# A change to a kernel

A Trainium2 kernel in raw Bass. Each change is traced through the code before it is run; then its result is given, and at the end why.

## The inputs

From the reference program:

~~~python
kernel_name = 'mk_seq_preln_d2_jaxref_r8_7530a3'
~~~

The reference program's inputs, by name, type and shape:

~~~text
L0_attn_h: float32 [4, 1024, 128]
L0_attn_Wqvk: float32 [128, 384]
L0_attn_Wo: float32 [128, 128]
L0_ffn_router_w: float32 [128, 8]
L0_ffn_gate_proj: float32 [8, 128, 352]
L0_ffn_up_proj: float32 [8, 128, 352]
L0_ffn_down_proj: float32 [8, 352, 128]
L1_attn_w_q: float32 [128, 128]
L1_attn_w_k: float32 [128, 32]
L1_attn_w_v: float32 [128, 32]
L1_attn_w_o: float32 [128, 128]
L1_attn_g: float32 [128]
L1_ffn_W1: float32 [128, 512]
L1_ffn_b1: float32 [512]
L1_ffn_quantum_phases: float32 [512]
L1_ffn_quantum_weights_real: float32 [512]
L1_ffn_quantum_weights_imag: float32 [512]
L1_ffn_W2: float32 [512, 128]
L1_ffn_b2: float32 [128]
~~~

## The kernel

This version passes the check below. Parts that the changes do not touch are left out, as marked.

~~~python
from contextlib import ExitStack
import numpy as np
# ... lines 3 to 8 stand in the diff
AX = mybir.AxisListType.X
P = 128
B, S, D = 4, 1024, 128
H, HD, KV = 16, 8, 4
T = B * S // P
GT = 4
NG = T // GT
GW = GT * P
# ... lines 17 to 20 left out
LN_EPS = 1e-5
RMS_EPS = float(np.finfo(np.float32).eps)
# ... lines 23 to 31 stand in the diff
TWO_PI = 2.0 * np.pi
C1 = 6.28125
# ... lines 34 to 40 stand in the diff
        self.eng, self.sem, self.start, self.n, self.own_wait = eng, sem, 0, 0, own_wait
    def done(self, ins):
        self.n += 1
        ins.then_inc(self.sem, 1)
        self.eng.wait_ge(self.sem, self.start + self.n)
        if self.own_wait:
            self.eng.nop(nofuse=True)
    def loop(self, turn, each):
        self.first = self.start + self.n
        self.start, self.n = self.first + turn * each, 0
# ... lines 51 to 53 left out
class Heads:
    def __init__(self, causal, letters):
        self.causal = causal
# ... lines 57 to 66 left out
    def keys(self, i):
        return P * (i + 1) if self.causal else S
    def order(self, letters):
        out, count, borrowed = [], dict.fromkeys("abpmsctn", 0), []
        for at, letter in enumerate(letters):
# ... lines 72 to 87 left out
            else:
                kind = {"n": "ON", "s": "MC"}[letter]
# ... lines 90 to 97 left out
EARLY = {
    "tensor": [{1: (0, 0), 3: (0, 1), 6: (0, 2), 8: (0, 3)}, {1: (0, 0), 3: (0, 1), 6: (0, 2), 7: (1, 0), 9: (1, 1)}],
    "vector": [{0: (0, 0), 3: (0, 1), 5: (0, 2), 8: (0, 3)}, {0: (0, 0), 3: (0, 1), 5: (0, 2), 6: (1, 0), 9: (1, 1), 11: (1, 2)}],
# ... lines 101 to 111 stand in the diff
    with ExitStack() as ctx:
        def sb(name, shape, dt=F32):
            return ctx.enter_context(nc.sbuf_tensor(name, shape, dt))
        def sem(name):
            return ctx.enter_context(nc.semaphore(name))
# ... lines 117 to 143 stand in the diff
        wg = sb("wg", [P, E, F0])
        wu = sb("wu", [P, E, F0])
        wd = sb("wd", [P, len(FCH), E, D])
        wq1 = sb("wq1", [P, D])
        wk1 = sb("wk1", [P, KV * HD])
        wv1 = sb("wv1", [P, KV * HD])
# ... lines 150 to 173 left out
        tokens = sb("tokens", [P, GT, D])
        tokens2 = sb("tokens2", [P, GT, D])
# ... lines 176 to 184 stand in the diff
        rb = sb("rb", [P, GT, E])
        rc = sb("rc", [P, GT, E])
# ... lines 187 to 195 left out
        cos_th = sb("cos_th", [P, FC])
        coef = sb("coef", [P, FC])
# ... lines 198 to 203 stand in the diff
            return 2 * (unit % 2)
# ... lines 205 to 218 stand in the diff
            s[l]["parts_written"] = [sem(f"parts_written{l}_{half}") for half in range(2)]
        loaded = [[sem(f"loaded{l}_{k}") for k in range(SLOTS)] for l in range(2)]
        pre = {n: sem("pre_" + n) for n in
               ("attn_staged", "a_turned", "a_ready", "wo_out", "stats", "rstd", "normed", "turned", "h_ready",
                "logits", "shifted", "exped", "ranked", "weights")}
        moe = {n: sem("moe_" + n) for n in ("gate", "up", "silu", "mul", "down", "acc")}
        ff = {n: sem("ff_" + n) for n in
              ("attn_staged", "a_turned", "a_ready", "wo_out", "added", "stats", "rstd", "normed", "turned", "h_ready",
               "hidden", "arg", "hid", "turns", "reduced", "sine", "mixed", "relu", "y_out", "y_ready", "stored")}
        theta = {n: sem("theta_" + n) for n in ("reduced", "sines")}
# ... lines 229 to 235 left out
            (b2r[:, :], b2.rearrange("(a d) -> a d", a=1).broadcast_to([P, D])), (ropeT[:, :], rope),
        ]
# ... lines 238 to 245 stand in the diff
        def _(sp):
            for b in range(B):
                tiles = slice(b * BT, (b + 1) * BT)
                sp.dma_start(x[:, tiles, :], x_dram[:, tiles, :]).then_inc(x_in[b], 16)
            for semaphore in starting:
                sp.sem_inc(semaphore, 1)
            sp.sem_inc(ff["y_out"], FC)
# ... lines 253 to 274 stand in the diff
                for q in range(2):
                    load(0, q)
                sp.wait_ge(sl["v_taken"], NG + AT_ONE)
                for half in range(2):
                    sp.wait_ge(sl["parts_written"][half], 32 * (NG // 2))
                load(0, 2)
                negmax_rows(0, 0)
                def batch(b, final):
                    for q in range(4):
                        g = 4 * b + q
                        if q == 0 or not final:
                            sp.wait_ge(sl["o_turned"], 2 * g + AT_ONE)
                            load(b if q == 0 else b + 1, (q + 3) % 4)
                        if q < 3 or not final:
                            negmax_rows((q + 1) % 4, g + 1)
                with sp.Fori(0, B - 1) as b:
                    batch(b, False)
                batch(B - 1, True)
            with sp.Fori(0, NG) as u:
                sp.wait_ge(ff["y_ready"], u + 1 + AT_ONE)
                sp.dma_start(out_dram[:, bass.ts(u, GT), :], y[:, :, :]).then_inc(ff["stored"], 16)
            sp.wait_ge(ff["stored"], 16 * NG + AT_ONE)
        @block.gpsimd
# ... lines 298 to 317 stand in the diff
                apart(pool)
                own.done(pool.tensor_scalar(rtmp[:, :], mv[:, :, 1], LN_EPS, 1.0, ALU.add, ALU.mult))
                pool.tensor_tensor(rstd[:, :], rtmp[:, :], power[:, :], ALU.pow).then_inc(done, 1)
            def inverse_of_batches():
                for b in range(B):
                    pool.wait_ge(s[0]["stats_ready"], b + 1)
                    apart(pool)
                    tiles = slice(b * BT, (b + 1) * BT)
                    own.done(pool.tensor_scalar(rtmp_b[:, tiles], mv_all[:, tiles, 1], LN_EPS, 1.0, ALU.add, ALU.mult))
                    own.done(pool.tensor_tensor(rstd_all[:, tiles], rtmp_b[:, tiles], power_b[:, :], ALU.pow))
                    pool.sem_inc(rstd_first if b == 0 else s[0]["rstd_ready"], 1)
            def inverse_rms(u):
# ... lines 330 to 338 left out
                own.done(pool.tensor_tensor(rstd_all[:, bass.ts(u, GT)], rms[:, :], rtmp1[:, :], ALU.mult))
                pool.sem_inc(s[1]["rstd_ready"], 1)
            def write_parts(l):
                sl = s[l]
                rows_k = P if l == 0 else KV * HD
                with pool.Fori(0, NG // 2) as v:
                    for half in range(2):
                        u = 2 * v + half
                        pool.wait_ge(sl["split_done"], 2 * u + 2 + AT_ONE)
                        pool.dma_start(q_parts[l][:, :, bass.ts(u, GW)].rearrange("c p n -> p c n"),
# ... lines 349 to 355 stand in the diff
            inverse(pre["stats"], pre["rstd"], 0)
            with pool.Fori(0, NG - 1) as u:
# ... lines 358 to 363 left out
            def turn_counts(u, c):
                pool.wait_ge(ff["arg"], FC * u + c + 1 + AT_ONE)
                apart(pool)
                own.done(pool.tensor_scalar(turns[:, c, :], arg[:, c, :], 1.0, ROUND, ALU.mult, ALU.add))
                pool.tensor_scalar(turns[:, c, :], turns[:, c, :], -ROUND, 1.0,
                                   ALU.add, ALU.mult).then_inc(ff["turns"], 1)
            def add_b2(u):
                pool.wait_ge(ff["stored"], 16 * u + AT_ONE)
# ... lines 372 to 393 left out
        def _(pe):
            def turn(src, bank, done):
                for k in range(GT):
                    last = pe.transpose(ps[:, bank, k * P:(k + 1) * P], src[:, k, :], ident[:, :])
                last.then_inc(done, 1)
            def project(l):
                sl = s[l]
                if l == 0:
                    wq, wv, wk = (wqvk[:, n * D:(n + 1) * D] for n in range(3))
# ... lines 403 to 409 stand in the diff
                def projected(u, half):
                    h, bank = (hT, aT)[half], 4 * half
                    pe.wait_ge(sl["h_ready"], u + 1)
                    if not isinstance(u, int) or u >= 2:
                        pe.wait_ge(read, 2 * u - 2 + AT_ONE)
                        pe.wait_ge(sl["v_taken"], u - 1 + AT_ONE)
                    pe.matmul(ps[:, bank + 1, :], wq, h[:, :], start=True, stop=True).then_inc(sl["q_out"], 1)
                    pe.matmul(ps[0:rk, bank + 2, :], wk, h[:, :], start=True, stop=True).then_inc(sl["k_out"], 1)
# ... lines 418 to 432 left out
                pe.wait_ge(read, 2 * NG - 2 + AT_ONE)
                pe.wait_ge(sl["v_taken"], NG - 1 + AT_ONE)
            def attention(l):
                sl, hd = s[l], LAYERS[l]
                G, nB = hd.G, 4 * hd.G
                rows = HD + 1
# ... lines 439 to 456 stand in the diff
                        if kind == "ON":
                            pe.wait_ge(sl["attn_done"], 2 * g + h + 1 + AT_ONE)
                        else:
                            pe.wait_ge(sl["negmaxT_ready"], g + 2)
                def free(k, g):
# ... lines 462 to 464 left out
                    pe.wait_ge(sl["max_done"], n - 1)
                def pass_b(g, q, m, j):
                    i = 4 * m + j
                    n = nB * g + i
                    h, t = hd.groups[m]
# ... lines 470 to 482 stand in the diff
                    c = hd.cols(m)
                    if t == 0:
                        pe.wait_ge(sl["o_copied"], 2 * g + h + AT_ONE)
                    for j in range(4):
                        n = nB * g + 4 * m + j
                        pe.wait_ge(sl["exp_done"], n + 4)
                        kj = j if l == 0 else 0
                        last = pe.matmul(ps[32 * j:32 * j + rows, PV_BANK, c:HALF],
                                         V[:, q, t, kj * rows:(kj + 1) * rows],
                                         probs[:, (4 * m + j) % PR, c:HALF],
                                         start=(t == 0), stop=(m == hd.last_of_half[h]), skip_group_check=True)
# ... lines 494 to 501 stand in the diff
                    for k in range(4):
                        last = pe.transpose(ps[:, bank, k * P:(k + 1) * P], oT[:, k * P:(k + 1) * P], ident[:, :])
                    last.then_inc(sl["o_turned"], 1)
                def quad_loaded(b, q):
                    pe.wait_ge(loaded[l][q], 16 * QUAD_LOADS * (b + 1))
                quad_loaded(0, 0)
                for n in range(32):
                    pass_a(0, 0, n // 8, n % 8)
                quad_loaded(0, 1)
                for n in range(8):
                    if n == 2:
                        pe.wait_ge(sl["max_done"], 32 + 2)
# ... lines 514 to 516 left out
                    pass_a(1, 1, 0, n)
                def batch(b, final):
# ... lines 519 to 525 stand in the diff
                            elif ev[0] == "A":
                                k = ev[1]
                                if k == 0:
                                    for kind, h in hd.readers[32]:
                                        assert kind == "ON"
                                        pe.wait_ge(sl["attn_done"], 2 * g + h - 1 + AT_ONE)
                                if more_1:
                                    borrowed(k, g)
                                if k < 24 and more_1:
                                    pass_a(g + 1, (q + 1) % 4, 1 + k // 8, k % 8)
                                if k >= 24 and more_2:
                                    if k == 24:
                                        quad_loaded(b + (q >= 2), (q + 2) % 4)
                                    pass_a(g + 2, (q + 2) % 4, 0, k % 8)
                            elif ev[0] == "PV":
                                pv(g, q, ev[1])
                                if final and q == 3 and ev[1] in EARLY["tensor"][l]:
                                    pe.wait_ge(sl["max_done"], 32 * NQ)
                                    (prepare, ff_prepare)[l](*EARLY["tensor"][l][ev[1]], early=True)
                            elif ev[0] == "MT" and more_1:
                                free(ev[2], g)
                                pe.wait_ge(sl["attn_done"], 2 * g + ev[3] + AT_ONE)
                                negmax_turn(g + 1, turn_bank(ev[2]))
                            elif ev[0] == "OT":
                                free(ev[2], g)
# ... lines 551 to 557 stand in the diff
                batch(B - 1, True)
                pe.wait_ge(sl["attn_done"], 2 * NQ + AT_ONE)
            def prepare(u, stage, early=False):
                first, second = (1, 3) if early else (6, 7)
                if stage == 0:
                    pe.wait_ge(pre["attn_staged"], u + 1)
                    pe.wait_ge(pre["h_ready"], u)
                    turn(tokens, first, pre["a_turned"])
# ... lines 566 to 581 left out
            def gate_up(u, e):
                for c, (f, w) in enumerate(FCH):
                    n = 3 * (E * u + e) + c
                    par = (3 * e + c) % 2
# ... lines 586 to 610 left out
            def ff_prepare(u, stage, early=False):
                first, second, third = (1, 3, 1) if early else (0, 1, 7)
# ... lines 613 to 635 left out
            def ff_out(u, c):
                pe.wait_ge(ff["relu"], FC * u + c + 1)
                if c == 0:
                    pe.wait_ge(ff["y_ready"], u + AT_ONE)
# ... lines 640 to 643 left out
            def feed_forward(u, before=True, now=True, following=True, more=True):
# ... lines 645 to 659 left out
                if before:
                    ff_out(u - 1, 2)
# ... lines 662 to 668 stand in the diff
            attention(0)
            with pe.Fori(0, NG - 1) as u:
# ... lines 671 to 675 left out
            with pe.Fori(0, NG - 3) as v:
# ... lines 677 to 681 left out
        def _(act):
            act.dma_start(wqvk[:, :], Wqvk).then_inc(wqvk_in, 16)
            for dst, src in weights:
                act.dma_start(dst, src).then_inc(w_in, 16)
# ... lines 686 to 688 left out
            def project(l):
                sl = s[l]
                nh = H if l == 0 else KV
                rows = (P, P if l == 0 else KV * HD)
                def input_of(u, half):
# ... lines 694 to 697 left out
                    if l == 0:
                        act.activation(h[:, :], ps[:, 4 * half, :], ACT.Copy).then_inc(sl["h_ready"], 1)
# ... lines 700 to 702 left out
                def body(v, half, more):
# ... lines 704 to 706 left out
                    for n in range(2):
                        r = rows[n]
                        if l == 0:
                            act.wait_ge(sl[("q_out", "k_out")[n]], u + 1)
                            src = ps[0:r, 4 * half + 1 + n, :]
# ... lines 712 to 728 stand in the diff
                    input_of(half, half)
                for half in range(2):
                    body(0, half, True)
                with act.Fori(0, NG // 2 - 2) as v:
# ... lines 733 to 736 left out
            def attention(l):
                sl, hd = s[l], LAYERS[l]
                G, nB = hd.G, 4 * hd.G
# ... lines 740 to 747 stand in the diff
                    for q in range(4):
                        g = 4 * b + q
                        for ev in hd.events:
                            if ev[0] == "B":
                                m, j = ev[1], ev[2]
                                n = nB * g + 4 * m + j
                                c = hd.cols(m)
                                act.wait_ge(sl["scoresT"], n + 1)
                                if j == 0:
                                    act.wait_ge(sl["pv_done"], G * g + m + 1)
                                act.activation(probs[:, (4 * m + j) % PR, c:HALF], ps[:, B_BANKS[(4 * m + j) % 3], c:HALF],
                                               ACT.Exp, scale=SCALE).then_inc(sl["exp_done"], 1)
                            elif ev[0] == "OC":
                                act.wait_ge(sl["pv_done"], G * g + hd.last_of_half[ev[1]] + 3)
                                act.activation(oT[:, :], ps[:, PV_BANK, :], ACT.Copy)\
                                    .then_inc(sl["o_copied"], 1)
                            elif ev[0] == "PV" and final and q == 3 and ev[1] in EARLY["scalar"][l]:
                                (prepare, ff_prepare)[l](*EARLY["scalar"][l][ev[1]], early=True)
                            elif ev[0] == "MC" and not (final and q == 3):
                                negmax_copy(g + 1, turn_bank(ev[2]))
# ... lines 768 to 770 left out
            def prepare(u, stage, early=False):
                first = 1 if early else 6
                if stage == 0:
                    act.wait_ge(pre["a_turned"], u + 1)
                    act.activation(aT[:, :], ps[:, first, :], ACT.Copy).then_inc(pre["a_ready"], 1)
                elif stage == 2:
# ... lines 777 to 779 left out
                    act.activation(hT_all[:, bass.ts(u, GW)], ps[:, first, :], ACT.Copy).then_inc(pre["h_ready"], 1)
# ... lines 781 to 783 left out
            def experts(u, more):
                for e in range(E):
                    for c, (f, w) in enumerate(FCH):
                        n = 3 * (E * u + e) + c
                        par = (3 * e + c) % 2
                        act.wait_ge(moe["gate"], n + 1)
                        act.wait_ge(moe["mul"], n + 1)
                        act.activation(gated[0:w, par, :], ps[0:w, par, :], ACT.Silu).then_inc(moe["silu"], 1)
# ... lines 792 to 797 left out
            def ff_prepare(u, stage, early=False):
                first, third = (1, 1) if early else (0, 7)
                if stage == 0:
                    act.wait_ge(ff["a_turned"], u + 1 + AT_ONE)
                    act.activation(aT[:, :], ps[:, first, :], ACT.Copy).then_inc(ff["a_ready"], 1)
# ... lines 803 to 809 stand in the diff
                experts(u, True)
            experts(NG - 1, False)
# ... lines 812 to 845 left out
            with act.Fori(0, NG - 3) as v:
# ... lines 847 to 849 left out
            feed_forward(NG, now=False, following=False, more=False)
        @block.vector
# ... lines 852 to 858 stand in the diff
            def reduce_angle(dst, src):
                own.done(dve.tensor_scalar(tc1[:, :], src, 1.0 / TWO_PI, ROUND, ALU.mult, ALU.add))
                own.done(dve.tensor_scalar(tc1[:, :], tc1[:, :], ROUND, None, ALU.subtract))
                own.done(dve.scalar_tensor_tensor(tc2[:, :], tc1[:, :], -C1, src, ALU.mult, ALU.add))
                own.done(dve.scalar_tensor_tensor(tc2[:, :], tc1[:, :], -C2, tc2[:, :], ALU.mult, ALU.add))
# ... lines 864 to 887 left out
            def normalise(u, rstd_ready, dst, done):
                dve.wait_ge(rstd_ready, u + 1)
# ... lines 890 to 893 left out
            def project(l):
                sl = s[l]
                rows = (P, P if l == 0 else KV * HD)
# ... lines 897 to 907 left out
                def norm(u):
                    if l == 1:
                        dve.wait_ge(sl["rstd_ready"], u + 1 + AT_ONE)
# ... lines 911 to 914 left out
                    for k in range(GT):
                        last = dve.tensor_scalar(tokens[:, k, :], x[:, u * GT + k, :], mv_all[:, u * GT + k, 0:1],
                                                 rstd_all[:, bass.ds(u * GT + k, 1)], ALU.subtract, ALU.mult)
                    last.then_inc(sl["normed"], 1)
                def body(u, half, more):
                    src = [ps[0:rows[n], 4 * half + 1 + n, :] for n in range(2)]
# ... lines 921 to 941 stand in the diff
                norm(0)
                norm(1)
                if l == 0:
                    dve.wait_ge(sl["rstd_ready"], B - 1 + AT_ONE)
                with dve.Fori(0, NG // 2 - 1) as v:
# ... lines 947 to 950 left out
            def attention(l):
                sl, hd = s[l], LAYERS[l]
# ... lines 953 to 971 stand in the diff
                    own.done(dve.reciprocal(rden[:, :, :], o[:, :, :, HD]))
                    dst = attn[:, bass.ds(8 * b + 4 * h, 4), :]
                    dst = dst.rearrange("p k (a c i) -> p k a c i", a=4, c=4)
                    dst = dst[:, :, q, :, :] if l == 0 else dst[:, :, :, q, :]
                    dve.tensor_tensor(dst, o[:, :, :, 0:HD], rden[:, :, :].unsqueeze(3).broadcast_to([P, 4, 4, HD]),
                                      ALU.mult).then_inc(sl["attn_done"], 1)
# ... lines 978 to 982 left out
                def batch(b, final):
                    for q in range(4):
                        g = 4 * b + q
                        more_1, more_2 = not (final and q == 3), not (final and q >= 2)
                        for ev in hd.events:
                            if ev[0] == "A":
                                k = ev[1]
                                if k < 24 and more_1:
                                    row_max(g + 1, 1 + k // 8, k % 8, (q + 1) % 2)
                                if k >= 24 and more_2:
                                    row_max(g + 2, 0, k % 8, q % 2)
                                if k == 23 and more_1:
                                    negmax_split(g + 1, (q + 1) % 2)
                            elif ev[0] == "PV" and final and q == 3 and ev[1] in EARLY["vector"][l]:
                                dve.wait_ge(sl["attn_done"], 2 * 4 + AT_ONE)
# ... lines 998 to 1004 stand in the diff
                own.end_loop(B - 1, per)
                batch(B - 1, True)
            def over_e(a):
                return a.unsqueeze(2).broadcast_to([P, GT, E])
            def prepare(u, stage, early=False):
                second = 3 if early else 7
                if stage == 0:
                    dve.tensor_copy(tokens[:, :, :], attn[:, bass.ts(u, GT), :]).then_inc(pre["attn_staged"], 1)
# ... lines 1013 to 1020 left out
                elif stage == 3:
# ... lines 1022 to 1024 left out
                    dve.tensor_tensor(ra[:, :, :], lg, over_e(r1[:, :]), ALU.subtract).then_inc(pre["shifted"], 1)
# ... lines 1026 to 1046 left out
            def multiply(u, e):
                for c, (f, w) in enumerate(FCH):
                    n = 3 * (E * u + e) + c
                    par = (3 * e + c) % 2
                    if c == 0 and e:
                        dve.wait_ge(moe["down"], E * u + e - 1 + AT_ONE)
# ... lines 1053 to 1056 left out
            def accumulate(u, e):
                n = E * u + e
                dve.wait_ge(moe["down"], n + 1 + AT_ONE)
# ... lines 1060 to 1067 left out
            def statistics_rms(u):
                dve.wait_ge(s[1]["rstd_ready"], u + AT_ONE)
# ... lines 1070 to 1078 left out
                dve.tensor_copy(mv_all[:, bass.ts(u, GT), :], mv1[:, :, :]).then_inc(s[1]["stats_ready"], 1)
# ... lines 1080 to 1096 left out
            def ff_prepare(u, stage, early=False):
                second = 3 if early else 1
                if stage == 0:
                    dve.wait_ge(ff["a_turned"], u + AT_ONE)
                    dve.tensor_copy(tokens[:, :, :], attn[:, bass.ts(u, GT), :]).then_inc(ff["attn_staged"], 1)
# ... lines 1102 to 1113 left out
            dve.wait_ge(s[0]["attn_done"], 2 * NQ + AT_ONE)
# ... lines 1115 to 1123 left out
            dve.wait_ge(s[1]["attn_done"], 2 * NQ + AT_ONE)
# ... lines 1125 to 1164 left out
def rope_table():
# ... lines 1166 to 1170 left out
    return np.ascontiguousarray(np.tile(factor.T, (H, 1)), dtype=np.float32)
# ... lines 1172 to 1187 left out
~~~

## The check

Each version is built for the chip and then run in the instruction-level simulator with its race detector on. The run must end, and the outputs must be finite and agree with the reference within bounds. A version can fail by a data race, a semaphore race, a deadlock, NaN or inf, wrong values, a read of memory that it has not written, or a refusal by the build. The simulator fills memory that was never written with NaN and refuses most reads of bytes that still belong to an earlier tile.

## Change 1, to the kernel above

~~~diff
--- before.py
+++ after.py
@@ -3,6 +3,7 @@
 import concourse.bass as bass
 from concourse import mybir
 F32 = mybir.dt.float32
+F32R = mybir.dt.float32r
 BF16 = mybir.dt.bfloat16
 ALU = mybir.AluOpType
 ACT = mybir.ActivationFunctionType
@@ -23,9 +24,11 @@
 SCALE = 1.0 / float(np.sqrt(D))
 MASKED = -1e30
 NQ = B * 4
-SPL = 3
-CROSS = SPL * SPL * HD
+SPL = 2
+ROWS = SPL * SPL * HD
+CROSS = ROWS + 1
 KROWS = CROSS + SPL
+LANE = 64
 SLOTS = 4
 PR = 8
 HALF = 512
@@ -34,7 +37,6 @@
 C2 = float(TWO_PI - C1)
 ROUND = 12582912.0
 PI_IN = 3.1415925
-TWO_ONES = float(np.uint32(0x3F803F80).view(np.float32))
 AT_ONE = 1
 class Chain:
     def __init__(self, eng, sem, own_wait=False):
@@ -101,11 +103,11 @@
     "scalar": [{2: (0, 0), 7: (0, 2), 9: (0, 3)}, {2: (0, 0), 7: (0, 1), 8: (1, 0)}],
 }
 LAYERS = [Heads(True, ORDERS[0]), Heads(False, ORDERS[1])]
-QUAD_LOADS = 2 * SPL * SPL + 1
+QUAD_LOADS = 4 * SPL * SPL + 1
 def build(nc, h_in, Wqvk, Wo0, router_w, gate_proj, up_proj, down_proj, w_q, w_k, w_v, w_o, g_rms,
           W1, b1, phases, w_real, w_imag, W2, b2, rope, out):
-    q_parts = [nc.dram_tensor(f"q_parts{l}", (SPL, P, B * S), BF16, kind="Internal").ap() for l in range(2)]
-    k_parts = [nc.dram_tensor(f"k_parts{l}", (SPL, r, B * S), BF16, kind="Internal").ap()
+    q_parts = [nc.dram_tensor(f"q_parts{l}", (SPL, P, B * S), F32, kind="Internal").ap() for l in range(2)]
+    k_parts = [nc.dram_tensor(f"k_parts{l}", (SPL, r, B * S), F32, kind="Internal").ap()
                for l, r in enumerate((P, KV * HD))]
     x_dram = h_in.rearrange("b (t p) d -> p (b t) d", p=P)
     out_dram = out.rearrange("b (t p) d -> p (b t) d", p=P)
@@ -117,27 +119,28 @@
         x = sb("x", [P, T, D])
         attn = sb("attn", [P, T, D])
         v1 = sb("v1", [P, T, H * (HD + 1)])
-        Q = sb("Q", [P, SLOTS, 4, S], BF16)
-        K = sb("K", [P, SLOTS, 4, S], BF16)
+        half_at = (nc.sbuf_base + 31) // 32 * 32
+        spare = sb("spare", [P, SLOTS * 2 * S])
+        spare_k = sb("spare_k", [P, SLOTS * 2 * S])
+        Q = nc.alloc_sbuf_tensor_at("Q", [P, SLOTS, 2, S], F32R, offset=half_at)
+        K = nc.alloc_sbuf_tensor_at("K", [P, SLOTS, 2, S], F32R, offset=half_at + SLOTS * 2 * S * 4)
         V = sb("V", [P, SLOTS, 8, 4 * (HD + 1)])
         probs = sb("probs", [P, PR, HALF])
         oT = sb("oT", [P, HALF])
         rowmax = sb("rowmax", [P, 2, 32])
-        negmax = sb("negmax", [P, SPL, 32], BF16)
-        negrest = sb("negrest", [P, 32])
-        negmaxT = sb("negmaxT", [SPL * 32, P], BF16)
+        negmax_w = sb("negmax_w", [P, P])
+        negmax = negmax_w[:, 0:SPL * 32].rearrange("p (a c n) -> p a c n", a=2, c=SPL)
+        negmaxT = sb("negmaxT", [SPL * 32, P])
         rden = sb("rden", [P, 4, 4])
-        spare = Q[:, :, :, :].rearrange("p s j n -> p (s j n)").bitcast(F32)
         hT_all = spare[:, 0:B * S]
         acts = spare[:, B * S:B * S + 6 * GW].rearrange("p (a c n) -> p a c n", a=2, c=len(FCH))
         gated = spare[:, B * S + 6 * GW:B * S + 8 * GW].rearrange("p (a n) -> p a n", a=2)
         act1 = spare[:, B * S:B * S + FC * GW].rearrange("p (c n) -> p c n", c=FC)
-        spare_k = K[:, :, :, :].rearrange("p s j n -> p (s j n)").bitcast(F32)
         hid, arg, turns = (spare_k[:, n * FC * GW:(n + 1) * FC * GW].rearrange("p (c n) -> p c n", c=FC)
                            for n in range(3))
         ident = sb("ident", [P, P])
-        identb = sb("identb", [P, P], BF16)
-        causal = sb("causal", [P, P], BF16)
+        identb = sb("identb", [P, 2, P], BF16)
+        causal = sb("causal", [P, 2, P], BF16)
         wqvk = sb("wqvk", [P, 3 * D])
         wo0 = sb("wo0", [P, D])
         wr = sb("wr", [P, E])
@@ -176,9 +179,7 @@
         hT = sb("hT", [P, GW])
         aT = sb("aT", [P, GW])
         qk32 = probs[:, 0:2, :]
-        rest = probs[:, 2:4, :]
-        parts = spare[:, B * S:B * S + 2 * SPL * GW].bitcast(BF16)\
-            .rearrange("p (two a c n) -> p two a c n", two=2, a=2, c=SPL)
+        parts = spare[:, B * S:B * S + 4 * SPL * GW].rearrange("p (two a c n) -> p two a c n", two=2, a=2, c=SPL)
         ew = sb("ew", [P, T, E])
         lower = sb("lower", [P, E, E])
         ra = sb("ra", [P, GT, E])
@@ -198,6 +199,10 @@
         argb = sb("argb", [P, FC])
         y = sb("y", [P, GT, D])
         ps = ctx.enter_context(nc.psum_tensor("ps", [P, 8, 512], F32))
+        def column(j, i):
+            return 16 * (j % 2) + 8 * (j // 2) + i
+        def lane(j, rows):
+            return slice(LANE * (j % 2), LANE * (j % 2) + rows)
         def score_a(n):
             return ps[:, 2 * n:2 * n + 2, :].rearrange("p b n -> p (b n)")
         def turn_bank(unit):
@@ -205,14 +210,14 @@
         PV_BANK, B_BANKS = 6, (4, 5, 7)
         x_in = [sem(f"x_in{b}") for b in range(B)]
         wqvk_in, w_in = sem("wqvk_in"), sem("w_in")
-        consts, k_ones = sem("consts"), sem("k_ones")
+        consts, k_ones, pads = sem("consts"), sem("k_ones"), sem("pads")
         rstd_first = sem("rstd_first")
         vec, pool_own = sem("vector_own"), sem("gpsimd_own")
         names = ("normed", "turned", "h_ready", "stats_ready", "rstd_ready", "q_out", "k_out", "v_out",
-                 "qk_sb", "v_taken", "hi_done", "rest_done", "mid_done", "split_done", "scores", "max_done",
+                 "qk_sb", "v_taken", "hi_done", "split_done", "scores", "max_done",
                  "negmax_ready", "negmaxT_psum", "negmaxT_ready", "negmax_rows", "scoresT", "exp_done", "pv_done",
                  "o_copied", "o_turned", "attn_done")
-        from_one = ("rstd_ready", "qk_sb", "v_taken", "rest_done", "split_done", "o_copied", "o_turned",
+        from_one = ("rstd_ready", "qk_sb", "v_taken", "split_done", "o_copied", "o_turned",
                     "attn_done")
         s = [{n: sem(f"{n}{l}") for n in names} for l in range(2)]
         for l in range(2):
@@ -238,8 +243,8 @@
         starting = [s[l][n] for l in range(2) for n in from_one] + [moe["down"]] + \
             [ff[n] for n in ("arg", "y_ready", "a_turned", "stored")]
         block = ctx.enter_context(nc.Block())
-        def ones_rows(a, b):
-            return K[64:96, a:b, :, :].rearrange("p s j n -> p (s j n)").bitcast(F32)
+        def slots(tile, a, b):
+            return tile[:, a * 2 * S:b * 2 * S]
         def apart(eng):
             eng.nop(nofuse=True)
         @block.sync
@@ -253,22 +258,33 @@
             for l in range(2):
                 sl = s[l]
                 def load(b, q):
-                    for a in range(SPL):
-                        heads = q_parts[l][a, :, bass.ts(b, S)].rearrange("(h i) n -> i h n", i=HD)
-                        heads = heads[:, 4 * q:4 * q + 4, :] if l == 0 else heads[:, q:H:KV, :]
-                        for r in range(SPL):
-                            row = (a * SPL + r) * HD
-                            sp.dma_start(Q[row:row + HD, q, :, :], heads).then_inc(loaded[l][q], 16)
-                            keys = k_parts[l][r, :, bass.ts(b, S)].rearrange("(h i) n -> i h n", i=HD)
-                            keys = keys[:, 4 * q:4 * q + 4, :] if l == 0 else keys[:, q:q + 1, :]
-                            sp.dma_start(K[row:row + HD, q, 0:keys.shape[1], :], keys).then_inc(loaded[l][q], 16)
+                    for par in range(2):
+                        for a in range(SPL):
+                            heads = q_parts[l][a, :, bass.ts(b, S)].rearrange("(h i) n -> i h n", i=HD)
+                            heads = heads[:, 4 * q + par:4 * q + 4:2, :] if l == 0 else heads[:, q + KV * par:H:2 * KV, :]
+                            for r in range(SPL):
+                                row = LANE * par + (a * SPL + r) * HD
+                                sp.dma_start(Q[row:row + HD, q, :, :].bitcast(F32), heads).then_inc(loaded[l][q], 16)
+                                keys = k_parts[l][r, :, bass.ts(b, S)].rearrange("(h i) n -> i h n", i=HD)
+                                keys = keys[:, 4 * q + par:4 * q + 4:2, :] if l == 0 else keys[:, q:q + 1, :]
+                                sp.dma_start(K[row:row + HD, q, 0:keys.shape[1], :].bitcast(F32), keys)\
+                                    .then_inc(loaded[l][q], 16)
                     w = (HD + 1) * (4 if l == 0 else 1)
                     sp.dma_start(V[:, q, :, 0:w], v1[:, bass.ts(b, 8), w * q:w * q + w]).then_inc(loaded[l][q], 16)
                 def negmax_rows(q, g):
                     sp.wait_ge(sl["negmaxT_ready"], g + 1)
-                    sp.dma_start(Q[CROSS:KROWS, q, :, :].rearrange("c j (i n) -> c (j i) n", n=P),
-                                 negmaxT[:, :]).then_inc(sl["negmax_rows"], 16)
-                sp.wait_ge(k_ones, 2)
+                    for par in range(2):
+                        rows = Q[LANE * par + CROSS:LANE * par + KROWS, q, :, :].bitcast(F32)
+                        sp.dma_start(rows.rearrange("c j (i n) -> c (j i) n", n=P),
+                                     negmaxT[32 * par:32 * par + 32, :]).then_inc(sl["negmax_rows"], 16)
+                if l == 0:
+                    sp.wait_ge(k_ones, 3)
+                    for par in range(2):
+                        row = LANE * par + ROWS
+                        for a in (0, 2):
+                            sp.dma_start(slots(spare_k, a, a + 2)[row:row + 1, :], slots(spare, 0, 2)[row:row + 1, :])\
+                                .then_inc(pads, 16)
+                    sp.wait_ge(pads, 64)
                 sp.wait_ge(sl["v_taken"], 2 + AT_ONE)
                 for half in range(2):
                     sp.wait_ge(sl["parts_written"][half], 32)
@@ -298,20 +314,24 @@
         def _(pool):
             own = Chain(pool, pool_own, own_wait=True)
             own.done(pool.memset(ident[:, :], 0.0))
-            own.done(pool.memset(identb[:, :], 0.0))
-            own.done(pool.memset(causal[:, :], 0.0))
+            own.done(pool.memset(negmax_w[:, :], 0.0))
+            own.done(pool.memset(identb[:, :, :], 0.0))
+            own.done(pool.memset(causal[:, :, :], 0.0))
             own.done(pool.memset(lower[:, :, :], 0.0))
             own.done(pool.memset(power[:, :], -0.5))
             own.done(pool.memset(power_b[:, :], -0.5))
-            for m in (ident, identb):
-                pool.affine_select(out=m[:, :], in_=m[:, :], compare_op=ALU.not_equal, fill=1.0, base=0,
-                                   pattern=[[-1, P]], channel_multiplier=1).then_inc(consts, 1)
-            pool.affine_select(out=causal[:, :], in_=causal[:, :], compare_op=ALU.is_ge, fill=MASKED, base=0,
-                               pattern=[[-1, P]], channel_multiplier=1).then_inc(consts, 1)
+            own.done(pool.affine_select(out=ident[:, :], in_=ident[:, :], compare_op=ALU.not_equal, fill=1.0, base=0,
+                                        pattern=[[-1, P]], channel_multiplier=1))
+            for par in range(2):
+                rows = slice(LANE * par, LANE * par + LANE)
+                own.done(pool.affine_select(out=identb[rows, :, :], in_=identb[rows, :, :], compare_op=ALU.not_equal,
+                                            fill=1.0, base=0, pattern=[[LANE, 2], [-1, P]], channel_multiplier=1))
+                own.done(pool.affine_select(out=causal[rows, :, :], in_=causal[rows, :, :], compare_op=ALU.is_ge,
+                                            fill=MASKED, base=0, pattern=[[LANE, 2], [-1, P]], channel_multiplier=1))
             pool.affine_select(out=lower[:, :, :], in_=lower[:, :, :], compare_op=ALU.is_ge, fill=1.0, base=0,
                                pattern=[[-1, E], [1, E]], channel_multiplier=0).then_inc(consts, 1)
             pool.memset(v1[:, :, HD::HD + 1], 1.0).then_inc(consts, 1)
-            pool.wait_ge(consts, 5)
+            pool.wait_ge(consts, 2)
             apart(pool)
             def inverse(ready, done, u):
                 pool.wait_ge(ready, u + 1)
@@ -349,7 +369,7 @@
                                        parts[:, half, 0, :, :]).then_inc(sl["parts_written"][half], 16)
                         pool.dma_start(k_parts[l][:, :, bass.ts(u, GW)].rearrange("c p n -> p c n"),
                                        parts[0:rows_k, half, 1, :, :]).then_inc(sl["parts_written"][half], 16)
-            own.done(pool.memset(ones_rows(0, 2), TWO_ONES))
+            own.done(pool.memset(slots(spare_k, 0, 2), 1.0))
             pool.sem_inc(k_ones, 1)
             inverse_of_batches()
             write_parts(0)
@@ -403,7 +423,7 @@
                     rk, wd_v = P, D
                 else:
                     wq, wk, wv, rk, wd_v = wq1[:, :], wk1[:, :], wv1[:, :], KV * HD, KV * HD
-                read = sl["rest_done"] if l == 0 else sl["qk_sb"]
+                read = sl["split_done"] if l == 0 else sl["qk_sb"]
                 def turned(u, half):
                     pe.wait_ge(sl["normed"], u + 1)
                     turn(tokens, 4 * half, sl["turned"])
@@ -439,18 +459,19 @@
                 def pass_a(quad, slot, j, i):
                     n = 32 * quad + 8 * j + i
                     buf = score_a(i % 2)
-                    kj = j if l == 0 else 0
+                    kj = j // 2 if l == 0 else 0
                     if not isinstance(n, int) or n >= 2:
                         pe.wait_ge(sl["max_done"], n - 1)
                     w = hd.keys(i)
                     for c in range(0, w, 512):
                         e = min(c + 512, w)
                         diag = hd.causal and e == w
-                        last = pe.matmul(buf[:, c:e], Q[0:CROSS, slot, j, i * P:(i + 1) * P],
-                                         K[0:CROSS, slot, kj, c:e], start=True, stop=not diag)
+                        last = pe.matmul(buf[:, c:e], Q[lane(j, CROSS), slot, j // 2, i * P:(i + 1) * P],
+                                         K[lane(j, CROSS), slot, kj, c:e], start=True, stop=not diag)
                         if diag:
-                            last = pe.matmul(buf[:, w - P:w], identb[:, :], causal[:, :],
-                                             start=False, stop=True)
+                            for part in range(2):
+                                last = pe.matmul(buf[:, w - P:w], identb[lane(j, LANE), part, :],
+                                                 causal[lane(j, LANE), part, :], start=False, stop=part == 1)
                     last.then_inc(sl["scores"], 1)
                 def borrowed(k, g):
                     for kind, h in hd.readers[k]:
@@ -470,13 +491,15 @@
                     c = hd.cols(m)
                     bank = B_BANKS[i % 3]
                     pe.wait_ge(sl["exp_done"], n + 1 if i or nB % 3 == 0 else n + 3)
-                    kj = j if l == 0 else 0
+                    kj = j // 2 if l == 0 else 0
                     diag = hd.diagonal(m)
-                    last = pe.matmul(ps[:, bank, c:HALF], K[0:KROWS, q, kj, t * P:(t + 1) * P],
-                                     Q[0:KROWS, q, j, h * HALF + c:(h + 1) * HALF], start=True, stop=not diag)
+                    last = pe.matmul(ps[:, bank, c:HALF], K[lane(j, KROWS), q, kj, t * P:(t + 1) * P],
+                                     Q[lane(j, KROWS), q, j // 2, h * HALF + c:(h + 1) * HALF],
+                                     start=True, stop=not diag)
                     if diag:
-                        last = pe.matmul(ps[:, bank, c:c + P], causal[:, :], identb[:, :],
-                                         start=False, stop=True)
+                        for part in range(2):
+                            last = pe.matmul(ps[:, bank, c:c + P], causal[lane(j, LANE), part, :],
+                                             identb[lane(j, LANE), part, :], start=False, stop=part == 1)
                     last.then_inc(sl["scoresT"], 1)
                 def pv(g, q, m):
                     h, t = hd.groups[m]
@@ -494,8 +517,7 @@
                     last.then_inc(sl["pv_done"], 1)
                 def negmax_turn(g, bank):
                     pe.wait_ge(sl["negmax_ready"], g + 1)
-                    pe.transpose(ps[0:SPL * 32, bank, 0:P // 2].bitcast(BF16),
-                                 negmax[:, :, :].rearrange("p c n -> p (c n)"), identb[:, :])\
+                    pe.transpose(ps[:, bank, 0:P], negmax_w[:, :], ident[:, :])\
                         .then_inc(sl["negmaxT_psum"], 1)
                 def out_turn(g, h, bank):
                     pe.wait_ge(sl["o_copied"], 2 * g + h + 1 + AT_ONE)
@@ -519,7 +541,7 @@
                     for q in range(4):
                         g = 4 * b + q
                         more_1, more_2 = not (final and q == 3), not (final and q >= 2)
-                        pe.wait_ge(sl["negmax_rows"], 16 * (g + 1))
+                        pe.wait_ge(sl["negmax_rows"], 32 * (g + 1))
                         for ev in hd.events:
                             if ev[0] == "B":
                                 pass_b(g, q, ev[1], ev[2])
@@ -551,7 +573,7 @@
                                 pe.wait_ge(sl["attn_done"], 2 * g + ev[1] + AT_ONE)
                                 pe.wait_ge(sl["negmaxT_ready"], g + 1 + (ev[3] if more_1 else 0))
                                 out_turn(g, ev[1], turn_bank(ev[2]))
-                pe.wait_ge(sl["rest_done"] if l == 0 else sl["qk_sb"], 2 * NG + AT_ONE)
+                pe.wait_ge(sl["split_done"] if l == 0 else sl["qk_sb"], 2 * NG + AT_ONE)
                 pe.wait_ge(sl["v_taken"], NG + AT_ONE)
                 with pe.Fori(0, B - 1) as b:
                     batch(b, False)
@@ -662,7 +684,7 @@
                     ff_out(u - 1, 3)
                 if now:
                     ff_out(u, 0)
-            pe.wait_ge(consts, 5)
+            pe.wait_ge(consts, 2)
             pe.wait_ge(wqvk_in, 16)
             project(0)
             pe.wait_ge(w_in, 16 * len(weights))
@@ -712,17 +734,13 @@
                         else:
                             act.wait_ge(sl["qk_sb"], 2 * u + n + 1 + AT_ONE)
                             src = qk32[0:r, n, :]
-                        act.activation(parts[0:r, half, n, 0, :], src, ACT.Copy).then_inc(sl["hi_done"], 1)
+                        act.activation(parts[0:r, half, n, 0, :].bitcast(F32R), src, ACT.Copy)\
+                            .then_inc(sl["hi_done"], 1)
                     act.wait_ge(sl["v_out"], u + 1)
                     act.activation(v1[:, bass.ts(u, GT), 0:nh * (HD + 1)]
                                    .rearrange("p t (h i) -> p t h i", i=HD + 1)[:, :, :, 0:HD],
                                    ps[:, 4 * half + 3, 0:GT * nh * HD].rearrange("p (t h i) -> p t h i", t=GT, i=HD),
                                    ACT.Copy).then_inc(sl["v_taken"], 1)
-                    for n in range(2):
-                        r = rows[n]
-                        act.wait_ge(sl["rest_done"], 2 * u + n + 1 + AT_ONE)
-                        act.activation(parts[0:r, half, n, 1, :], rest[0:r, n, :], ACT.Copy)\
-                            .then_inc(sl["mid_done"], 1)
                     if more:
                         input_of(u + 2, half)
                 for half in range(2):
@@ -740,8 +758,8 @@
                 def negmax_copy(g, bank):
                     act.wait_ge(sl["negmaxT_psum"], g + 1)
                     if not isinstance(g, int) or g > 0:
-                        act.wait_ge(sl["negmax_rows"], 16 * g)
-                    act.activation(negmaxT[:, :], ps[0:SPL * 32, bank, 0:P // 2].bitcast(BF16),
+                        act.wait_ge(sl["negmax_rows"], 32 * g)
+                    act.activation(negmaxT[:, :], ps[0:SPL * 32, bank, 0:P],
                                    ACT.Copy).then_inc(sl["negmaxT_ready"], 1)
                 negmax_copy(0, turn_bank(1))
                 def batch(b, final):
@@ -803,7 +821,7 @@
                 else:
                     act.wait_ge(ff["turned"], u + 1)
                     act.activation(hT_all[:, bass.ts(u, GW)], ps[:, third, :], ACT.Copy).then_inc(ff["h_ready"], 1)
-            act.wait_ge(consts, 5)
+            act.wait_ge(consts, 2)
             project(0)
             attention(0)
             with act.Fori(0, NG - 1) as u:
@@ -852,7 +870,8 @@
         def _(dve):
             own = Chain(dve, vec)
             dve.sem_inc(moe["mul"], 2)
-            dve.memset(ones_rows(2, 4), TWO_ONES).then_inc(k_ones, 1)
+            dve.memset(slots(spare_k, 2, 4), 1.0).then_inc(k_ones, 1)
+            dve.memset(slots(spare, 0, 2), 0.0).then_inc(k_ones, 1)
             dve.sem_inc(moe["acc"], 2)
             for l in range(2):
                 dve.sem_inc(s[l]["pv_done"], 2)
@@ -921,21 +940,16 @@
                     if l == 1:
                         for n, out_sem in enumerate(("q_out", "k_out")):
                             dve.wait_ge(sl[out_sem], u + 1)
-                            dve.wait_ge(sl["rest_done"], 2 * u + AT_ONE)
+                            dve.wait_ge(sl["split_done"], 2 * u + AT_ONE)
                             dve.tensor_tensor(qk32[0:rows[n], n, :], src[n], ropeT[0:rows[n], half * GW:(half + 1) * GW],
                                               ALU.mult).then_inc(sl["qk_sb"], 1)
                             src[n] = qk32[0:rows[n], n, :]
                     if more:
                         norm(u + 2)
-                    dve.wait_ge(sl["split_done"], 2 * u + AT_ONE)
                     for n in range(2):
                         dve.wait_ge(sl["hi_done"], 2 * u + n + 1)
-                        dve.tensor_tensor(rest[0:rows[n], n, :], src[n], parts[0:rows[n], half, n, 0, :], ALU.subtract)\
-                            .then_inc(sl["rest_done"], 1)
-                    for n in range(2):
-                        dve.wait_ge(sl["mid_done"], 2 * u + n + 1)
-                        dve.tensor_tensor(parts[0:rows[n], half, n, 2, :], rest[0:rows[n], n, :],
-                                          parts[0:rows[n], half, n, 1, :], ALU.subtract).then_inc(sl["split_done"], 1)
+                        dve.tensor_tensor(parts[0:rows[n], half, n, 1, :], src[n], parts[0:rows[n], half, n, 0, :],
+                                          ALU.subtract).then_inc(sl["split_done"], 1)
                 if l == 0:
                     for b in range(B):
                         statistics_of_batch(b)
@@ -953,19 +967,16 @@
                 def row_max(quad, j, i, par):
                     n = 32 * quad + 8 * j + i
                     dve.wait_ge(sl["scores"], n + 1)
-                    dve.tensor_reduce(rowmax[:, par, 8 * j + i:8 * j + i + 1], score_a(i % 2)[:, 0:hd.keys(i)],
+                    dve.tensor_reduce(rowmax[:, par, column(j, i):column(j, i) + 1], score_a(i % 2)[:, 0:hd.keys(i)],
                                       AX, ALU.max).then_inc(sl["max_done"], 1)
                 def negmax_split(g, par):
                     dve.wait_ge(sl["max_done"], 32 * g + 32)
                     if not isinstance(g, int) or g > 0:
                         dve.wait_ge(sl["negmaxT_psum"], g)
-                    mx = rowmax[:, par, :]
-                    own.done(dve.tensor_scalar(negmax[:, 0, :], mx, -1.0, None, ALU.mult))
-                    own.done(dve.scalar_tensor_tensor(negrest[:, :], mx, -1.0, negmax[:, 0, :],
-                                                      ALU.mult, ALU.subtract))
-                    own.done(dve.tensor_copy(negmax[:, 1, :], negrest[:, :]))
-                    dve.tensor_tensor(negmax[:, 2, :], negrest[:, :], negmax[:, 1, :], ALU.subtract)\
-                        .then_inc(sl["negmax_ready"], 1)
+                    mx = rowmax[:, par, :].rearrange("p (a n) -> p a n", a=2)
+                    own.done(dve.tensor_scalar(negmax[:, :, 0, :].bitcast(F32R), mx, -1.0, None, ALU.mult))
+                    dve.scalar_tensor_tensor(negmax[:, :, 1, :], mx, -1.0, negmax[:, :, 0, :],
+                                             ALU.mult, ALU.subtract).then_inc(sl["negmax_ready"], 1)
                 def normalise_out(g, b, q, h, bank):
                     dve.wait_ge(sl["o_turned"], 2 * g + h + 1 + AT_ONE)
                     o = ps[:, bank, :].rearrange("p (k j c) -> p k j c", k=4, c=32)
@@ -998,7 +1009,7 @@
                                 (prepare, ff_prepare)[l](*EARLY["vector"][l][ev[1]], early=True)
                             elif ev[0] == "ON":
                                 normalise_out(g, b, q, ev[1], turn_bank(ev[2]))
-                per = 4 * (3 + 2)
+                per = 4 * (1 + 2)
                 with dve.Fori(0, B - 1) as b:
                     own.loop(b, per)
                     batch(b, False)
~~~

### Trace

1. Hunks in order.
- Constants: F32R added; SPL 3→2, ROWS=32, CROSS=33, KROWS=35, LANE=64, QUAD_LOADS=17.
- DRAM parts become F32.
- Q and K become F32R tensors placed over `spare` and `spare_k`. `negmax_w` is [128,128]. `identb` and `causal` gain a dimension of 2.
- `parts` is F32, and `rest` goes.
- `column` and `lane` helpers arrive, and semaphore `pads`; `rest_done` and `mid_done` go.
- SP loads by parity, sends two negmax rows per lane, and fills a pad row.
- Pool builds the masks per lane; `consts` counts 2.
- PE reads lanes; the negmax turn becomes a full fp32 transpose.
- ACT writes hi as F32R and its mid copy goes.
- DVE writes lo directly, negmax split takes two operations, `per` becomes 12.

2. Does the overlay match? `spare` holds 4*2*1024 = 8192 fp32 = 32768 bytes. `half_at` is `sbuf_base` rounded up to 32, taken directly before `spare`. Q is 4*2*1024*4 = 32768 bytes at `half_at`, and K starts 32768 later, where `spare_k` starts. One slot is 8192 bytes, 2048 fp32 columns. The old bf16 slot was 4*1024*2 = 8192 bytes, so every region of `hT_all`, `acts`, `act1` and `hid` meets the same slots as before. Small tiles grow by under 1 KiB; the total cannot be formed from the printed lines.

3. Is each load counted? Per parity and per `a`, two values of `r` with two DMAs: 2*2*2*2 = 16, plus V gives 17 = 4*4+1. Layer 0, q=1, par=1 takes heads 5, 7 into indices 0, 1, which are j=1, 3, as `j // 2` and `lane(j)` expect. Layer 1, q=1, par=1: `q + KV * par:H:2 * KV` gives 5, 13, the old j=1 and j=3. Keys in layer 1 go to index 0 and `kj` is 0. The Trainium skill's DMA page says a float32r destination always casts and a cast needs GpSimd; the `.bitcast(F32)` on both destinations avoids that on the SP queue.

4. Which rows does a cross product read? Q rows 0..32 and 64..96, with parts in 0..31 and 64..95. Rows 32 and 96 are extra. K there begins as 1.0, then SP copies zeros from `slots(spare, 0, 2)` into slots 0-1 and 2-3 at rows 32 and 96: 4 DMAs, 64, and `sp.wait_ge(pads, 64)` stands before the first load. `k_ones` reaches 1 from Pool plus 2 from DVE = 3, and SP waits for 3. K contributes zero there provided Q's byte is finite.

5. Is Q row 32 finite in every slot? Slots 0-1 are columns 0..4095, zeroed by DVE. Slots 2-3 are columns 4096..8191, and the zero memset does not touch them. `parts` spans `4*SPL*GW` = 4096 columns from 4096, exactly those. In layer 0 both n have 128 rows, both halves and both c are written, so rows 32 and 96 are finite. `load(0, 2)` waits for the full `parts_written`, and PE waits `loaded`, so the writes precede the read. In layer 1 the bytes hold finite leftovers or activations, while K's zero rows are not rewritten by loads (rows 0..31, 64..95).

6. Are K rows 33, 34, 97, 98 one? The memsets cover all partitions of all four slots, and pads touch only 32 and 96. The expert stage uses `spare`, not `spare_k`, so the ones last until layer 1.

7. Does the negmax reach the right row? `column(3, 5)` = 16+8+5 = 29. `negmax` has 2*2*16 = 64 columns; a=1, n=13, so hi is column 45 and lo 61. After the turn, rows 32..63 go to Q rows 97..98, c-major, with (j i) = 16 blocks; 13 is index 1, i=5, which is j=3. Correct. The transpose also reads columns 64..127 of `negmax_w`, zeroed by Pool before `consts`. PE waits `consts` 2 and DVE reaches the split only through PE's scores, so the memset is ordered before the DVE write.

8. Could `negmax_rows` be met early? Each g adds 32. SP sends g+1 only after `negmaxT_ready` g+2, and ACT writes that copy after `negmax_rows` reaches 32*(g+1). Only one pair is therefore in flight, and PE's 32*(g+1) means both DMAs landed.

9. Project, u=0: ACT writes parts hi for n=0, 1 and increments `hi_done`; DVE waits 1, then 2, and writes lo. u=2: PE waits `split_done` 3, two splits of u=0 plus the starting one, before reusing banks 1 and 2. ACT's read of those banks preceded `hi_done`, on which the split waited. u=7 is half 1, banks 5..7; pass A's banks 0..2 are released by `2 * NG - 2 + AT_ONE` = 15, and bank 3 by the `v_taken` wait behind it. The DVE write to lo of the same half has lost its direct guard `split_done` 2u, but that only ordered DVE against itself. The DMA reader is guarded through ACT's hi write, whose wait on `parts_written` would stand in lines left out (704-706).

10. Layer 1: the `qk32` overwrite waits `split_done` 2u+1, after all earlier lo operations and hence after ACT's reads. Exp writes into `probs` later follow PE's `max_done` waits before the batches, whose increments DVE makes after its last lo operations.

11. Row tiles in one bank? The PSUM page warns that writes from different row tiles to one bank × quadrant collide. In pass A both column halves and both diagonal parts use the same lane j. A buffer changes lane only at a new j, after `max_done` n-1, thus after the DVE read. In pass B bank `i % 3` waits for the exp three units back, or, at `i` = 0 in layer 1, for the exp directly before. PV and the transposes use all 128 rows. The 33 rows also occupy two 32-row groups, the same 64-row tile as 35 and 64 rows, so one accumulation group stays in one tile.

12. Do the masks add once? `identb[rows, part]` is 1 where local p + 64*part = column, and causal keeps p + 64*part ≥ column. The two matmuls sum k=0..63 and 64..127, start False, last with stop. This takes the channel index as counted from the slice's start; the Trainium skill does not say. Each select is followed by `own.done`, so the remaining increments, `lower` and `v1`, make 2.

13. Own chain: one negmax `done` and two reciprocals per quad, 4*(1+2) = 12 = `per`. The first split falls outside the loop, and `own.loop` starts from its count.

14. Precision and legality: hi is rounded by a F32R output, lo = src - hi, and all four products are kept, so two parts carry about fp32 detail. Matmul operands Q and K are both F32R. DMA-written F32 bytes read as F32R could meet a builder check that no printed line shows. Diagonal matmuls pair bf16 with bf16.

15. Weighing: no ordering, count or address fault was found. The riskiest new access is Q rows 32 and 96, closed by the DVE zero memset, the exact 4096-column span of `parts`, and `sp.wait_ge(pads, 64)`. The residual risk is the build's treatment of float32r operands, then the affine index on lane 64. The forecast is that the version passes.

Verdict before the run: it passes the check (chance of passing: 76 in 100).

### Result

The version failed with a semaphore race.

~~~text
SemaphoreRace: DVE (I-14559) increments semaphore 123:split_done0 from 3 to 4 and is not ordered after Pool (I-17974)'s wait for it >= 3, which can be met by SP (I-61) (incremented it to 1) and also by this update: on hardware the wait may pass after either.
~~~

## Trying a fix

`split_done0` starts with SP's increment to 1. DVE's two splits of u=0 bring it to 3, Pool's first threshold; DVE's first split of u=1 makes 3 to 4. Without SP's increment DVE's three would reach 3 too, so that update must follow SP's increment. The change deleted `dve.wait_ge(sl["split_done"], 2 * u + AT_ONE)`, which supplied this order in layer 0; `rstd_ready` does not, being incremented earlier in `starting`. Step 9 called that guard self-ordering only. The wait belongs back before the splits. The deleted `rest_done` wait on ACT likewise ordered `v_taken`: PE's wait at u=2 for 2 counts SP and ACT's u=0, yet ACT's u=1 is no longer held after SP. ACT gets a wait for `u + AT_ONE` there as well.

~~~diff
--- before.py
+++ after.py
@@ -738,4 +738,5 @@
                             .then_inc(sl["hi_done"], 1)
                     act.wait_ge(sl["v_out"], u + 1)
+                    act.wait_ge(sl["v_taken"], u + AT_ONE)
                     act.activation(v1[:, bass.ts(u, GT), 0:nh * (HD + 1)]
                                    .rearrange("p t (h i) -> p t h i", i=HD + 1)[:, :, :, 0:HD],
@@ -947,4 +948,5 @@
                     if more:
                         norm(u + 2)
+                    dve.wait_ge(sl["split_done"], 2 * u + AT_ONE)
                     for n in range(2):
                         dve.wait_ge(sl["hi_done"], 2 * u + n + 1)
~~~

Before unit u, `split_done` holds 2u+1 and `v_taken` holds u+1, so both waits are met by SP's starting increment and the engine's own earlier ones. Neither can deadlock, since SP makes these increments without waiting. They place every later update after SP's. No space or count changes. The main risk is a further fault hidden behind this race: another order lost with `rest_done` and `mid_done`, or float32r values and masks not yet reached. Chance of passing: 77 in 100.

The patched version read memory that it had not written, or went out of bounds.

~~~text
RuntimeError: Attempt to read data for sbuf tensor Q_49 (id: 11) accessed memory that's potentially conflicting with
  - spare (line 116, 
~~~

### A second try, on top of the first

The `split_done` race is no longer reported; a fault it hid shows. A read of `Q` met bytes last written through `spare`. Only `KROWS` rows per lane are read; loads write rows 0-31 and 64-95, negmax rows 33-34 and 97-98. Rows 32 and 96 hold only `spare` writes: the zero memset and `parts`. Step 5 proved them finite but overlooked ownership. `K` has the same slip: rows 32-34 and 96-98 were written through `spare_k`. The separate tensors set this off; earlier both were views of one tensor. Each `load` must write Q's extra row through `Q`, also in layer 1, where `spare` reclaims it; any finite value serves against K's zero. `K`'s zero and ones rows need writes through `K`, once, as printed stages leave `spare_k` alone between layers.

~~~diff
--- before.py
+++ after.py
@@ -104,5 +104,5 @@
 }
 LAYERS = [Heads(True, ORDERS[0]), Heads(False, ORDERS[1])]
-QUAD_LOADS = 4 * SPL * SPL + 1
+QUAD_LOADS = 4 * SPL * SPL + 3
 def build(nc, h_in, Wqvk, Wo0, router_w, gate_proj, up_proj, down_proj, w_q, w_k, w_v, w_o, g_rms,
           W1, b1, phases, w_real, w_imag, W2, b2, rope, out):
@@ -270,4 +270,6 @@
                                 sp.dma_start(K[row:row + HD, q, 0:keys.shape[1], :].bitcast(F32), keys)\
                                     .then_inc(loaded[l][q], 16)
+                        sp.dma_start(Q[LANE * par + ROWS:LANE * par + CROSS, q, :, :].bitcast(F32), heads[0:1, :, :])\
+                            .then_inc(loaded[l][q], 16)
                     w = (HD + 1) * (4 if l == 0 else 1)
                     sp.dma_start(V[:, q, :, 0:w], v1[:, bass.ts(b, 8), w * q:w * q + w]).then_inc(loaded[l][q], 16)
@@ -279,11 +281,13 @@
                                      negmaxT[32 * par:32 * par + 32, :]).then_inc(sl["negmax_rows"], 16)
                 if l == 0:
-                    sp.wait_ge(k_ones, 3)
+                    sp.wait_ge(k_ones, 2)
                     for par in range(2):
                         row = LANE * par + ROWS
-                        for a in (0, 2):
-                            sp.dma_start(slots(spare_k, a, a + 2)[row:row + 1, :], slots(spare, 0, 2)[row:row + 1, :])\
-                                .then_inc(pads, 16)
-                    sp.wait_ge(pads, 64)
+                        for a in range(SLOTS):
+                            for at, first, end in ((0, row, row + 1), (1, row + 1, row + 1 + SPL)):
+                                sp.dma_start(K[first:end, a, :, :].bitcast(F32),
+                                             slots(spare, at, at + 1)[first:end, :].rearrange("p (j n) -> p j n", j=2))\
+                                    .then_inc(pads, 16)
+                    sp.wait_ge(pads, 256)
                 sp.wait_ge(sl["v_taken"], 2 + AT_ONE)
                 for half in range(2):
@@ -370,6 +374,4 @@
                         pool.dma_start(k_parts[l][:, :, bass.ts(u, GW)].rearrange("c p n -> p c n"),
                                        parts[0:rows_k, half, 1, :, :]).then_inc(sl["parts_written"][half], 16)
-            own.done(pool.memset(slots(spare_k, 0, 2), 1.0))
-            pool.sem_inc(k_ones, 1)
             inverse_of_batches()
             write_parts(0)
@@ -872,6 +874,6 @@
             own = Chain(dve, vec)
             dve.sem_inc(moe["mul"], 2)
-            dve.memset(slots(spare_k, 2, 4), 1.0).then_inc(k_ones, 1)
-            dve.memset(slots(spare, 0, 2), 0.0).then_inc(k_ones, 1)
+            dve.memset(slots(spare, 0, 1), 0.0).then_inc(k_ones, 1)
+            dve.memset(slots(spare, 1, 2), 1.0).then_inc(k_ones, 1)
             dve.sem_inc(moe["acc"], 2)
             for l in range(2):
~~~

Every row that PE reads from `Q` or `K` is now written through that tensor. The counts follow: 19 DMAs per quad load, two memsets for `k_ones`, and 16 pad DMAs giving 256. The pad wait comes before any load overwrites its sources in `spare`. No tensor grows. The residual risks are the same ownership slip at an unprinted read, a float32r precision or mask fault not yet reached, and the shapes of the new DMAs. Chance of passing: 66 in 100.

The patched version passed the check.

The run confirms the two patches together; nothing ran on a chip. They clear both reports, and `v_taken`'s wait, resting on left-out ACT lines and run only with the rest, is unproven. "Each `load` must write Q's extra row" is false: after a slot's first load in a layer, no printed write through `spare` touches that row before the slot's last read there (the early `hT_all` write meets slot 0 only during the last quad, which reads slot 3), so once per slot and layer is enough. It costs two DMAs per load; in layer 1 the restored wait repeats an existing one.

## Why change 1 failed

The rule comes from the first message: an increment that a wait did not count, but that could meet it in place of one that it counted, must follow the wait, or the increments that the wait counted. Before the change, DVE's wait for `2 * u + AT_ONE` gave that order: at u=0 it asks for 1, which only SP can supply.

By the code a chip would not be harmed by this pair (not run): without SP's unit Pool waits longer, and both of u=0's splits are complete either way. SP issues its increments after unblocked DMA starts, so they arrive.

The second rule is the check's: it refuses most reads of bytes that still belong to another tensor, these matmuls' reads included, whether or not the bytes are finite. A write through `spare` sets values but leaves the bytes with `spare`, so every row in a matmul's operand has to be written through `Q` or `K` after the last write through the other name. By the code (not run on a chip) the second patch only quiets this check: without it, the extra rows of `Q` already held finite values against zero rows of `K`, and the ones rows already held ones. Before the change no second tensor lay on those bytes: `spare` and `spare_k` were bitcast views of `Q` and `K`.

The trace in hindsight. Step 9 went wrong. It dismissed the deleted wait: "that only ordered DVE against itself". That assumed every unit in `split_done` comes from DVE. Step 9 itself counts "two splits of u=0 plus the starting one", and `for semaphore in starting: sp.sem_inc(semaphore, 1)` shows that SP supplies the starting one.

Steps 5 and 6 asked only whether the extra rows were finite, zero or one, and not through which tensor they were last written. Step 2 had already laid `Q` over `spare` and compared only offsets and sizes.

Step 15's "no ordering, count or address fault was found" therefore falls. Its concern with float32r and the affine index is not what the runs reported, and the patched version passed with both as they were. Other counts recomputed here hold for the failing version: 17 loads, 64 for `pads`, 12 for `per`, and 15 for PE's last `read` wait.

To carry over. When a change removes a wait on a semaphore that another engine starts at one, evaluate its threshold on the first trip. If only the start increment can meet it, find another path that puts each later increment after the increments that a wait counted, the start increment among them, or after the wait itself. When a change lays two tensors over the same bytes, list for every row read through one name the last write and the name it went through.
